# A change to a kernel

A Trainium2 kernel in raw Bass. Each change is traced through the code before it is run; then its result is given, and at the end why.

## The inputs

From the reference program:

~~~python
kernel_name = 'mk_sandwich_d1_jaxref_r4_19a851'
~~~

The reference program's inputs, by name, type and shape:

~~~text
L0_attn_x: float32 [4, 1024, 512]
L0_attn_time_decay: float32 [512]
L0_attn_time_first: float32 [512]
L0_attn_time_mix_k: float32 [1, 1, 512]
L0_attn_time_mix_v: float32 [1, 1, 512]
L0_attn_time_mix_r: float32 [1, 1, 512]
L0_attn_Wk: float32 [512, 512]
L0_attn_Wv: float32 [512, 512]
L0_attn_Wr: float32 [512, 512]
L0_attn_Wo: float32 [512, 512]
L0_ffn_gate_w: float32 [64, 512]
L0_ffn_e_bias: float32 [64]
L0_ffn_w1: float32 [64, 256, 512]
L0_ffn_w2: float32 [64, 512, 256]
L0_ffn_shared_up_w: float32 [1024, 512]
L0_ffn_shared_down_w: float32 [512, 1024]
~~~

## The kernel

This version passes the check below. Parts that the changes do not touch are left out, as marked.

~~~python
import concourse.bass as bass
from concourse import mybir
from contextlib import ExitStack
F32 = mybir.dt.float32
F32R = mybir.dt.float32r
BF16 = mybir.dt.bfloat16
I32 = mybir.dt.int32
U32 = mybir.dt.uint32
ALU = mybir.AluOpType
ACT = mybir.ActivationFunctionType
AX = mybir.AxisListType
P = 128
C = 512
CK = C // P
B, T = 4, 1024
N = B * T
TT = 512
ST = TT // P
NT = N // TT
EPS = 1e-5
NEG_BIG = -1e38
E, GROUPS, TOPG, TOPK = 64, 8, 4, 6
# ... lines 23 to 26 left out
SJ = SH // P
IK = HID // P
ROUTE_SCALE = 2.5
EB, WB = 4, 4
LOWEST = 3e38
ROUTED = 3
RS = 3
FIRST_STEP, LAST_STEP = 2, SJ * (NT - 1 - ROUTED) + 1
# ... lines 35 to 42 left out
def sandwich(nc, t):
    ctx = ExitStack()
    with ctx:
        arena_base = (nc.sbuf_base + 31) // 32 * 32
        places = {"": arena_base}
        def sb(name, shape, dt=F32, over=None):
# ... lines 49 to 51 left out
            if over is None:
# ... lines 53 to 56 left out
            return nc.alloc_sbuf_tensor_at(name, shape, dt, offset=places[name])
        def sem(name):
            return ctx.enter_context(nc.semaphore(name))
        weights = sb("weights", [P, 8, CK * C])
        ffn_w = sb("ffn_w", [P, 8, CK * C], F32R, over="weights")
        mix_ring = sb("mix_ring", [P, RING, TT])
        s_split = sb("s_split", [P, RING, TT], F32R, over="mix_ring")
        rw = sb("rw", [P, CK, TT])
        h_high = sb("h_high", [P, CK, TT], F32R, over="rw")
        h_low = sb("h_low", [P, CK, TT], F32R)
        xin = sb("xin", [P, ST, C])
        xres = sb("xres", [P, ST, C])
        xnd = sb("xnd", [P, CK, TT])
# ... lines 70 to 72 left out
        v_sb = sb("v_sb", [P, CK, TT])
        sr = sb("sr", [P, CK, TT])
        hb = sb("hb", [P, ST, C])
        run_max = sb("run_max", [P, 2, TT + 1])
        state = sb("state", [P, 2, 2, TT + 1])
        wkv = sb("wkv", [P, 12 * TT])
        unit = wkv[:, :].rearrange("p (b s t) -> p b s t", b=2, s=6)
# ... lines 80 to 82 left out
        stats = sb("stats", [P, ST, 6])
        mv = sb("mv", [P, 4, ST, 2])
        rstd = sb("rstd", [P, 4, ST])
        y_sum = sb("y_sum", [P, ST])
        wo_mean = sb("wo_mean", [P, CK])
        offset = sb("offset", [P, 4, ST])
# ... lines 89 to 92 left out
        banks = [ctx.enter_context(nc.psum_tensor(f"bank{g}", [P, 4, 512], F32)) for g in range(2)]
        y_bank = banks[1]
        up_bank, e_up_bank, turn_bank, route_bank = (banks[0][:, b, :] for b in range(4))
        table_bank = e_up_bank[:, 0:2 * E]
        names = """w_loaded0 w_loaded1 w_loaded2 w_loaded3 vec_loaded x_loaded x1_summed x1_stored h_stored
        wo_summed wo_meaned wo_ready decay_ready ident_ready half_ready
        ln1_stats ln1_moments ln1_rstd xn_ready turned xnT_ready shift_ready diff_ready mixed mix_used
        k_ready v_ready r_ready out_used y_ready
        ceiling_ready seeded max_scanned gap_ready boosted lifted carried exped e_times_v r_times_v scanned den_ready num_ready recip_ln recip_ready ns_ready
        resid_ready a_ready rw_ready
        y_squared ln2_rstd ln3_stats ln3_moments ln3_rstd h_ready
        dve_step pool_step
        blank_ready h_blank ysh_blank
        raw_loaded0 raw_loaded1 raw_loaded2 raw_loaded3 ffn_hi ffn_split s_loaded shared_added sd_negated sd_rest0 sd_rest1 sd_split gate_loaded bias_loaded
        number_made number_ready causal_ready ones_ready seen_ready needles_ready
# ... lines 108 to 114 stand in the diff
        def W(j):
            return weights[:, j, :].rearrange("p (k d) -> p k d", k=CK)
        def mix_slot(n):
            return mix_ring[:, n % RING, :]
        def flat(tile):
            return tile[:, :, :].rearrange("p a b -> p (a b)")
        raw = [weights[:, 6, :], weights[:, 7, :]]
        sd_raw = [k_sb[:, :, 2:4, :], v_sb[:, :, :].rearrange("p (a b) t -> p a b t", a=2)]
        blank_rows = flat(hb)[:, C:C + C + E]
        su_hi, su_lo = (ffn_w[:, 2 * n:2 * n + 2, :].rearrange("p a b -> p (a b)") for n in (2, 3))
        su = [w.rearrange("p (k d) -> p k d", k=CK) for w in (su_hi, su_lo)]
        sd_hi, sd_lo = ([ffn_w[:, 2 * q + w, :] for q in range(2)] for w in range(2))
        sd = [[w.rearrange("p (j c) -> p j c", j=SJ // 2) for w in part] for part in (sd_hi, sd_lo)]
        hT_hi, hT_lo, s_hi, s_lo = h_high, h_low, s_split[:, 0:3, :], s_split[:, 3:6, :]
        hT = flat(xnT)[:, 0:CK * TT].rearrange("p (k t) -> p k t", k=CK)
        relu = k_sb[:, 0, 0:2, :]
        square = k_sb[:, 1, 0:2, :]
        youts = [v_sb] * (NT - 2) + [xin, v_sb]
# ... lines 133 to 146 left out
        gather_token = consts[:, 488:488 + EB].bitcast(U32)
        scatter_token = consts[:, 492:492 + EB].bitcast(U32)
        e_gates = consts[:, 496:496 + EB]
        scratch = flat(xnd)
        at = [0]
        def carve(*shape, dt=F32):
# ... lines 153 to 157 left out
            if dt is not F32:
# ... lines 159 to 180 left out
        token_f, blank, token_list = (scratch[:, 640 + n * E:640 + (n + 1) * E] for n in range(3))
        flat_run_max = run_max[:, :, :].rearrange("p a b -> p (a b)")
        state_flat = state[:, :, :, :].rearrange("p a b c -> p (a b c)")
        hot = state_flat[:, 0:ST * TOPK * E].bitcast(BF16).rearrange("p (s k w e) -> p s k w e", s=ST, k=TOPK, w=2)
        at_place = flat(hb)[:, 0:ST * TOPK * CAP // 2].bitcast(BF16).rearrange("p (s k c) -> p s k c", s=ST, k=TOPK)
        halves = [wkv[:, b * CK * HID:(b + 1) * CK * HID] for b in range(6)] + \
                 [state_flat[:, b * CK * HID:(b + 1) * CK * HID] for b in range(2)]
        w1_sb = [w.rearrange("p (k i) -> p k i", k=CK) for w in halves[0::2]]
        w2_sb = [w.rearrange("p (k c) -> p k c", k=IK) for w in halves[1::2]]
        xd_sb = [flat(xres)[:, q * (C + E):(q + 1) * (C + E)] for q in range(EB - 1)] + [scratch[:, 0:C + E]]
        xdT = [flat(xnT)[:, q * C:(q + 1) * C].rearrange("p (k n) -> p k n", k=CK) for q in range(EB)]
        e_hidden = [flat_run_max[:, b * HID:(b + 1) * HID] for b in range(2)]
        e_act = [flat_run_max[:, (2 + b) * HID:(3 + b) * HID].rearrange("p (k n) -> p k n", k=IK) for b in range(2)]
# ... lines 194 to 202 stand in the diff
        gates_by_tile = t["h"][0:N, C:C + E].rearrange("(t s p) e -> t p s e", s=ST, p=P)
        ysh_by_tile = t["ysh"][0:N, :].rearrange("(t s p) c -> t p s c", s=ST, p=P)
        out_by_tile = t["out"].rearrange("(t s p) c -> t p s c", s=ST, p=P)
        def o_slot(k):
            return 3 if k % 2 == 0 else 0
        def y_of(tau):
            return xres if last(tau) else hb
        def x1_of(tau):
            return sr if last(tau) else xres
        def sd_half(q):
            return t["sd"][:, q, :].rearrange("p (a b t) -> p a b t", a=2, b=2)
        def tile_of(ap, tau):
            return ap[bass.ds(tau, 1)].rearrange("o p s c -> p (o s) c")
# ... lines 216 to 226 left out
        def experts_in(k, j):
            step = SJ * (k - ROUTED) + j
            return range(experts_until(step - 1), experts_until(step))
        def shared_bank(k, c):
            return (turn_bank, route_bank)[c % 2] if k <= ROUTED else turn_bank
        def rows_of(k):
            return xres if k <= ROUTED else xin
        def added_shared_before(e):
            return {experts_until(SJ * (k + 1 - ROUTED) - 1) + 2: k for k in range(ROUTED, NT - 2)}.get(e)
# ... lines 236 to 239 left out
        def within(e, ahead):
            return not (isinstance(e, int) and e + ahead >= E)
        def first(n):
            return isinstance(n, int) and n == 0
# ... lines 244 to 248 left out
        def _(sp):
            sp.dma_start(xin[:, :, :], x_by_tile[0]).then_inc(S["x_loaded"], 16)
# ... lines 251 to 255 left out
            sp.dma_start(xin[:, :, :], x_by_tile[1]).then_inc(S["x_loaded"], 16)
            sp.dma_start(flat(gate_w), t["gate"]).then_inc(S["gate_loaded"], 16)
            sp.dma_start(bias_row, t["e_bias"].to_broadcast([P, E])).then_inc(S["bias_loaded"], 16)
            def period(tau, par):
                if has(tau, 2):
                    sp.wait_ge(S["turned"], CK * (tau + 2))
                    sp.dma_start(xin[:, :, :], tile_of(x_by_tile, tau + 2)).then_inc(S["x_loaded"], 16)
                if first(tau):
# ... lines 264 to 281 left out
            def load_h(r):
# ... lines 283 to 285 left out
                sp.dma_start(xin[:, :, :], h_by_tile[r]).then_inc(S["h_loaded"], 16)
            def load_shared_h(k):
                if k == 1:
                    sp.wait_ge(S["h_stored"], 16 * NT)
                elif k == ROUTED + 1:
# ... lines 291 to 293 left out
                sp.dma_start(rows_of(k)[:, :, :], h_by_tile[k]).then_inc(S["s_loaded" if k <= ROUTED else "h_loaded"], 16)
            def load_expert(name, dst, e):
                sp.dma_start(dst[e % WB].rearrange("p k i -> p (k i)"), t[name][e]).then_inc(S[f"{name}_loaded{e % WB}"], 16)
            def store_shared(k):
                sp.wait_ge(S["yout_ready"], ST * (k + 1))
# ... lines 299 to 305 left out
            sp.dma_start(t["ysh"][N:N + P, :], hb[:, 1, :]).then_inc(S["ysh_blank"], 16)
            for k in range(ROUTED, NT):
                sp.dma_start(ysh_by_tile[k], hb[:, 1:2, :].to_broadcast([P, ST, C])).then_inc(S["ysh_blank"], 16)
            periods(sp, period)
            sp.wait_ge(S["rw_ready"], CK * NT)
            for e in range(WB - 1):
# ... lines 312 to 338 left out
            load_expert("w1", w1_sb, WB - 1)
            load_expert("w2", w2_sb, WB - 1)
            store_shared(ROUTED - 1)
            def load_x1(k):
                sp.dma_start(o_x[k], x1_by_tile[k]).then_inc(S[f"x1_loaded{k}"], 16)
            def load_sums(k):
                sp.dma_start(o_y[k], ysh_by_tile[k]).then_inc(S[f"ysh_loaded{k}"], 16)
            def store_out(k):
                sp.wait_ge(S["o_ready"], ST // 2 * (k + 1))
                sp.wait_ge(S["o_added"], ST // 2 * (k + 1))
                sp.dma_start(out_by_tile[k], o_y[k]).then_inc(S["out_stored"], 16)
            sp.wait_ge(S["x1_stored"], 16 * NT)
            sp.wait_ge(S["e_up"], 1)
            load_expert("w1", w1_sb, WB)
            def expert(e):
# ... lines 354 to 362 stand in the diff
                if e in turned_before:
                    load_shared_h(turned_before[e])
# ... lines 365 to 384 stand in the diff
        @block.tensor
        def _(pe):
            even, odd = banks
            def h_transpose(bank, c, rows=xin):
                for s in range(ST):
                    mm = pe.transpose(bank[:, s * P:(s + 1) * P], rows[:, s, c * P:(c + 1) * P], ident[:, :])
                mm.then_inc(S["h_chunk_turned"], 1)
            def logits(bank, k):
                pe.wait_ge(S["h_copied"], CK * (k + 1))
                if k == 6:
                    pe.wait_ge(S["h_lo_ready"], CK * 2 + 3)
                for s in range(ST):
                    for ck in range(CK):
                        mm = pe.matmul(bank[:, s * E:(s + 1) * E], hT[:, ck, s * P:(s + 1) * P], gate_w[:, ck, :],
                                       start=(ck == 0), stop=(ck == CK - 1))
                mm.then_inc(S["logits_done"], 1)
            def places(bank, k):
# ... lines 402 to 405 left out
                if first(k):
# ... lines 407 to 415 left out
            def table_add(r):
                pe.wait_ge(S["hots_ready"], 6 * (r + 1))
                for s in range(ST):
                    for k in range(TOPK):
                        mm = pe.matmul(table_bank, at_place[:, s, k, :], hot[:, s, k, :, :], start=(first(r) and s == 0 and k == 0),
                                       stop=(r == NT - 1 and s == ST - 1 and k == TOPK - 1))
                mm.then_inc(S["tabled"], 1)
            def transposes(bank, tau, *chunks):
                pe.wait_ge(S["xn_ready"], ST * (tau + 1))
                for c in chunks:
                    if not first(tau):
                        pe.wait_ge(S["v_ready"], 4 * (tau - 1) + c + 1)
                    for s in range(ST):
                        mm = pe.transpose(bank[:, c, s * P:(s + 1) * P], xin[:, s, c * P:(c + 1) * P], ident[:, :])
# ... lines 430 to 435 left out
            def output(bank, tau, ck):
                pe.wait_ge(S["rw_ready"], 4 * tau + ck + 1)
                for s in range(ST):
                    mm = pe.matmul(bank[:, s, :], rw[:, ck, s * P:(s + 1) * P], W(3)[:, ck, :], start=(ck == 0), stop=(ck == CK - 1))
# ... lines 440 to 514 left out
            def shared_turn(k, c):
                if k <= ROUTED:
# ... lines 517 to 527 left out
                else:
                    if c == 0:
                        pe.wait_ge(S["h_loaded"], 16 * (NT + k - ROUTED))
# ... lines 531 to 534 left out
            def up(k, j):
                if not (first(k) and j == 0):
# ... lines 537 to 545 left out
            def down(k, j):
                pe.wait_ge(S["s_lo_ready"], SJ * k + j + 1)
                if j == 0:
                    if first(k):
                        pe.wait_ge(S["sd_split"], 1)
                        pe.wait_ge(S["y_ready"], ST * NT)
                    else:
                        pe.wait_ge(S["yout_ready"], ST * k)
                if first(k) and j == SJ // 2:
                    pe.wait_ge(S["sd_split"], 2)
                w_hi, w_lo = (x[j // (SJ // 2)][:, j % (SJ // 2), :] for x in sd)
                for s in range(ST):
                    hi, lo = (x[:, j % 3, s * P:(s + 1) * P] for x in (s_hi, s_lo))
                    pe.matmul(y_bank[:, s, :], hi, w_hi, start=(j == 0), stop=False)
                    pe.matmul(y_bank[:, s, :], hi, w_lo, start=False, stop=False)
                    mm = pe.matmul(y_bank[:, s, :], lo, w_hi, start=False, stop=(j == SJ - 1))
                mm.then_inc(S["down_done"], 1)
            pe.wait_ge(S["ffn_split"], 2)
            def xd_transpose(e):
                q = e % EB
                pe.wait_ge(S[f"xd_loaded{q}"], 16 * (e // EB + 1))
# ... lines 567 to 573 left out
            def e_first(e):
                q = e % EB
                pe.wait_ge(S[f"w1_loaded{e % WB}"], 16 * (e // WB + 1))
# ... lines 577 to 579 left out
                for i in range(IK):
                    for ck in range(CK):
                        mm = pe.matmul(e_up_bank[:, i * CAP:(i + 1) * CAP], w1_sb[e % WB][:, ck, i * P:(i + 1) * P], xdT[q][:, ck, :],
                                       start=(ck == 0), stop=(ck == CK - 1))
                mm.then_inc(S["e_up"], 1)
            def e_second(e):
                b = e % 2
                pe.wait_ge(S[f"w2_loaded{e % WB}"], 16 * (e // WB + 1))
# ... lines 588 to 590 left out
                for i in range(IK):
                    mm = pe.matmul(route_bank, e_act[b][:, i, :], w2_sb[e % WB][:, i, :], start=(i == 0), stop=(i == IK - 1))
                mm.then_inc(S["e_down"], 1)
            def expert(e):
                if e == 0:
                    pe.wait_ge(S["table_ready"], 4)
                    pe.wait_ge(S["placed"], NT)
                    pe.wait_ge(S["h_lo_ready"], CK * (ROUTED + 1))
# ... lines 599 to 601 left out
                if within(e, 2):
                    xd_transpose(e + 2)
                if within(e, 1):
                    e_first(e + 1)
                e_second(e)
            turned = [CK * (ROUTED + 1)]
            def tile(k):
# ... lines 609 to 612 left out
                for j in range(SJ):
# ... lines 614 to 616 left out
                    if k < ROUTED:
# ... lines 618 to 655 left out
                if k == ROUTED - 1:
# ... lines 657 to 660 left out
        def _(act):
            even, odd = banks
            def ln1_normalise(tau):
                act.wait_ge(S["ln1_rstd"], 4 * tau + 4)
                for s in range(ST):
                    act.activation(xin[:, s, :], xin[:, s, :], ACT.Identity, scale=rstd[:, 0, s:s + 1],
                                   bias=offset[:, 0, s:s + 1]).then_inc(S["xn_ready"], 1)
# ... lines 668 to 678 left out
            def v_read(bank, tau, c):
# ... lines 680 to 682 left out
                act.activation(v_sb[:, c, :], bank[:, c, :], ACT.Copy).then_inc(S["v_ready"], 1)
            def r_read(bank, tau, c):
# ... lines 685 to 687 left out
                act.activation(sr[:, c, :], bank[:, c, :], ACT.Sigmoid).then_inc(S["r_ready"], 1)
# ... lines 689 to 703 left out
            def y_squares(bank, tau):
                if last(tau):
                    act.wait_ge(S["mix_used"], 12 * NT)
                elif first(tau):
                    act.wait_ge(S["h_blank"], 16)
                    act.wait_ge(S["ysh_blank"], 16 * (1 + NT - ROUTED))
                elif not (isinstance(tau, int) and tau < 1):
                    act.wait_ge(S["h_stored"], 16 * tau)
                for s in range(ST):
                    act.wait_ge(S["out_used"], 4 * tau + 4)
                    squares = mix_ring[:, s, :] if last(tau) else hb[:, s, :]
                    act.activation(squares, bank[:, s, :], ACT.Square, accum_out=y_sum[:, s:s + 1]).then_inc(S["y_squared"], 1)
            def y_scaled(bank, tau):
# ... lines 717 to 719 left out
                elif not first(tau):
                    act.wait_ge(S["x1_stored"], 16 * tau)
                for s in range(ST):
                    act.activation(x1_of(tau)[:, s, :], bank[:, s, :], ACT.Copy, scale=rstd[:, 1, s:s + 1]).then_inc(S["y_ready"], 1)
            def ln3_normalise(tau):
# ... lines 725 to 727 left out
                for s in range(ST):
                    act.activation(y_of(tau)[:, s, :], x1_of(tau)[:, s, :], ACT.Identity, scale=rstd[:, 2, s:s + 1],
                                   bias=offset[:, 2, s:s + 1]).then_inc(S["h_ready"], 1)
# ... lines 731 to 748 left out
            def h_copy(bank, r, c):
                if not first(r):
# ... lines 751 to 753 left out
                act.activation(hT[:, c, :], bank, ACT.Copy).then_inc(S["h_copied"], 1)
            def h_hi(k, c):
                if first(k):
                    act.wait_ge(S["out_used"], CK * (NT - 1) + c + 1)
                    act.wait_ge(S["h_copied"], c + 1)
                    act.activation(hT_hi[:, c, :], hT[:, c, :], ACT.Copy).then_inc(S["h_hi_ready"], 1)
# ... lines 760 to 763 left out
            def scores(bank, r):
                act.wait_ge(S["logits_done"], r + 1)
                if first(r):
# ... lines 767 to 786 left out
            def period(tau, par):
# ... lines 788 to 804 left out
                if here:
                    recip(tau, 1)
                    if first(tau):
# ... lines 808 to 841 left out
            def hidden(k, j):
                act.wait_ge(S["up_done"], SJ * k + j + 1)
                if first(k) and j == 0:
                    act.wait_ge(S["y_squared"], ST * NT)
                if not (first(k) and j < 2):
                    act.wait_ge(S["square_ready"], SJ * k + j - 1)
                act.activation(relu[:, j % 2, :], up_bank, ACT.Relu).then_inc(S["relu_ready"], 1)
                act.wait_ge(S["relu_ready"], SJ * k + j + 1)
                if not (first(k) and j < 3):
                    act.wait_ge(S["down_done"], SJ * k + j - (2 if j < 2 else 3) + 1)
                act.activation(s_hi[:, j % 3, :], relu[:, j % 2, :], ACT.Square).then_inc(S["s_hi_ready"], 1)
            def yout_read(k):
                act.wait_ge(S["down_done"], SJ * (k + 1))
                if 0 < k <= ROUTED:
                    act.wait_ge(S["ysh_stored"], 16 * k)
                if ROUTED < k < NT - 2:
# ... lines 858 to 865 stand in the diff
                q = e % EB
                act.wait_ge(S["xd_turned"], e + 1)
                if e == 0:
                    act.wait_ge(S["logits_done"], NT)
                if e >= EB:
                    act.wait_ge(S["e_up"], e - EB + 1)
                act.activation(xdT[q].rearrange("p k n -> p (k n)"), turn_bank, ACT.Copy).then_inc(S["xdT_ready"], 1)
            def e_relu(e):
                act.wait_ge(S["e_up"], e + 1)
                if e >= 2:
                    act.wait_ge(S["e_square"], e - 1)
                act.activation(e_hidden[e % 2], e_up_bank[:, 0:HID], ACT.Relu).then_inc(S["e_relu"], 1)
            def e_gate(e):
                q = e % EB
                act.wait_ge(S["e_down"], e + 1)
                act.wait_ge(S["scatter_index"], 2 * e + 2)
                if e >= EB:
                    act.wait_ge(S["added"], 16 * (e - EB + 1))
                act.activation(e_out[q], route_bank, ACT.Copy, scale=e_gates[:, q:q + 1]).then_inc(S["e_gated"], 1)
            def expert(e):
# ... lines 886 to 889 left out
                if within(e, 2):
                    xdT_read(e + 2)
                if within(e, 1):
                    e_relu(e + 1)
                e_gate(e)
            def tile(k):
# ... lines 896 to 899 left out
                for j in range(SJ):
# ... lines 901 to 903 left out
                    if first(k) and j == 0:
# ... lines 905 to 907 left out
                    if first(k) and j == 1:
                        sd_low(1)
                    if k < ROUTED:
# ... lines 911 to 916 left out
                        if n == 4:
                            ln3_normalise(NT - 1)
                        next_hi(*range(CK))
                    else:
                        todo = list(experts_in(k, j))
                        next_hi(0)
                        for e in todo[:1]:
                            expert(e)
                        next_hi(1)
                        for e in todo[1:2]:
                            expert(e)
                        next_hi(2)
                        for e in todo[2:]:
                            expert(e)
# ... lines 931 to 947 stand in the diff
            pool.memset(ident[:, :], 0.0).then_inc(S["ident_ready"], 1)
            pool.memset(neg_half[:, :], -0.5).then_inc(S["half_ready"], 1)
            pool.memset(ceiling[:, :], CEILING).then_inc(S["ceiling_ready"], 1)
            pool.wait_ge(S["ident_ready"], 1)
            pool.affine_select(out=ident[:, :], in_=ident[:, :], compare_op=ALU.not_equal, fill=1.0, base=0,
                               pattern=[[-1, P]], channel_multiplier=1).then_inc(S["ident_ready"], 1)
            pool.wait_ge(S["half_ready"], 1)
            def scale_and_offset(ln, tau):
                w = ln - 1
                pool.wait_ge(S[f"ln{ln}_moments"], ST * (tau + 1))
                pool.sem_inc(S["pool_step"], 1)
                pool.tensor_scalar(rstd[:, w, :], mv[:, w, :, 1], EPS, None, ALU.add).then_inc(S[f"ln{ln}_rstd"], 1)
                pool.tensor_scalar(offset[:, w, :], mv[:, w, :, 0], -1.0, None, ALU.mult).then_inc(S[f"ln{ln}_rstd"], 1)
                pool.wait_ge(S[f"ln{ln}_rstd"], 4 * tau + 2)
                pool.tensor_tensor(rstd[:, w, :], rstd[:, w, :], neg_half[:, :], ALU.pow).then_inc(S[f"ln{ln}_rstd"], 1)
                pool.wait_ge(S[f"ln{ln}_rstd"], 4 * tau + 3)
                pool.tensor_tensor(offset[:, w, :], offset[:, w, :], rstd[:, w, :], ALU.mult).then_inc(S[f"ln{ln}_rstd"], 1)
            def ln2_inv_std(tau):
                pool.wait_ge(S["y_squared"], ST * (tau + 1))
                pool.sem_inc(S["pool_step"], 1)
                pool.tensor_scalar(rstd[:, 1, :], y_sum[:, :], 1.0 / C, EPS, ALU.mult, ALU.add).then_inc(S["ln2_rstd"], 1)
                pool.wait_ge(S["ln2_rstd"], 2 * tau + 1)
                pool.tensor_tensor(rstd[:, 1, :], rstd[:, 1, :], neg_half[:, :], ALU.pow).then_inc(S["ln2_rstd"], 1)
            def add_residual(tau):
                pool.wait_ge(S["y_ready"], ST * (tau + 1))
                pool.dma_start(x1_of(tau)[:, :, :], tile_of(x_by_tile, tau), accum_op=ALU.add).then_inc(S["x1_summed"], 16)
            def sd_rest(q):
                pool.wait_ge(S["sd_negated"], q + 1)
                pool.dma_start(sd_raw[q], sd_half(q), accum_op=ALU.add).then_inc(S[f"sd_rest{q}"], 16)
# ... lines 977 to 987 left out
            pool.memset(hb[:, 1:3, :], 0.0).then_inc(S["blank_ready"], 1)
# ... lines 989 to 1005 left out
            def gather(e):
                q = e % EB
                pool.wait_ge(S["gather_index"], e + 1)
                if e >= EB:
                    pool.wait_ge(S["xd_turned"], e - EB + 1)
                pool.sem_inc(S["pool_step"], 1)
                pool.indirect_dma_start(xd_sb[q], None, t["h"], bass.IndirectOffsetOnAxis(ap=gather_token[:, q:q + 1], axis=0)).then_inc(S[f"xd_loaded{q}"], 16)
            pool.wait_ge(S["x1_stored"], 16 * NT)
            pool.wait_ge(S["h_stored"], 16 * NT)
            pool.wait_ge(S["h_blank"], 16)
            pool.wait_ge(S["gates_stored"], 16 * NT)
            pool.wait_ge(S["h_chunk_turned"], CK * (SHARED_TURN[ROUTED] + 1))
            for e in range(EB):
                gather(e)
# ... lines 1020 to 1030 stand in the diff
                    pool.wait_ge(S["ysh_stored"], 16 * ROUTED)
                    pool.wait_ge(S["ysh_blank"], 16 * (1 + NT - ROUTED))
                else:
                    pool.wait_ge(S["added"], 16 * e)
# ... lines 1035 to 1040 stand in the diff
            for e in range(E):
                expert(e)
            pool.wait_ge(S["added"], 16 * E)
            def add_sums(k):
                pool.wait_ge(S["yout_ready"], ST * (k + 1))
                pool.dma_start(o_y[k], ysh_by_tile[k], accum_op=ALU.add).then_inc(S[f"ysh_loaded{k}"], 16)
# ... lines 1047 to 1061 stand in the diff
                for s in range(ST // 2):
# ... lines 1063 to 1070 stand in the diff
            o_add(NT - 1)
        @block.vector
        def _(dve):
            def negate_decay():
                dve.wait_ge(S["decay_ready"], 1)
                dve.tensor_scalar(vecs[:, NEGW, :], vecs[:, DECAY, :], -1.0, None, ALU.mult).then_inc(S["decay_ready"], 1)
                dve.tensor_scalar(vecs[:, ROOM, :], vecs[:, TF, :], -1.0, CEILING, ALU.mult, ALU.add).then_inc(S["decay_ready"], 1)
            def centre_wo():
                dve.wait_ge(S["w_loaded3"], 16)
                dve.tensor_reduce(wo_mean[:, :], W(3), AX.X, ALU.add).then_inc(S["wo_summed"], 1)
                dve.wait_ge(S["wo_summed"], 1)
                dve.tensor_scalar(wo_mean[:, :], wo_mean[:, :], 1.0 / C, None, ALU.mult).then_inc(S["wo_meaned"], 1)
                dve.wait_ge(S["wo_meaned"], 1)
                dve.sem_inc(S["dve_step"], 1)
                for ck in range(CK):
                    dve.tensor_scalar(W(3)[:, ck, :], W(3)[:, ck, :], wo_mean[:, ck:ck + 1], -1.0, ALU.subtract, ALU.mult).then_inc(S["wo_ready"], 1)
            def moments(ln, src, tau):
                for s in range(ST):
                    dve.bn_stats(stats[:, s, :], src[:, s, :]).then_inc(S[f"ln{ln}_stats"], 1)
                dve.wait_ge(S[f"ln{ln}_stats"], ST * (tau + 1))
                dve.sem_inc(S["dve_step"], 1)
                for s in range(ST):
                    dve.bn_aggr(mv[:, ln - 1, s, :], stats[:, s, :]).then_inc(S[f"ln{ln}_moments"], 1)
            def ln1_moments(tau):
                dve.wait_ge(S["x_loaded"], 16 * (tau + 1))
                moments(1, xin, tau)
# ... lines 1097 to 1105 left out
            def diff(tau, ck):
                dve.wait_ge(S["xnT_ready"], 4 * tau + ck + 1)
                dve.tensor_tensor(xnd[:, ck, :], xnT[:, ck, 1:TT + 1], xnT[:, ck, 0:TT],
                                  ALU.subtract).then_inc(S["diff_ready"], 1)
            def mix(tau, j, ck):
# ... lines 1111 to 1115 left out
                dve.scalar_tensor_tensor(out=mix_slot(n), in0=xnd[:, ck, :], scalar=vecs[:, MK + j, ck:ck + 1],
                                         in1=xnT[:, ck, 0:TT], op0=ALU.mult, op1=ALU.add).then_inc(S["mixed"], 1)
            def gaps(tau, par, c):
# ... lines 1119 to 1129 left out
                dve.tensor_tensor_scan(run_max[:, b, 1:TT + 1], vecs[:, NEGW, c:c + 1].to_broadcast([P, TT]), k_sb[:, par, c, :],
                                       run_max[:, b, 0:1], ALU.add, ALU.max).then_inc(S["max_scanned"], 1)
# ... lines 1132 to 1135 left out
            def scans(tau, par, c):
# ... lines 1137 to 1141 left out
                dve.tensor_tensor(unit[:, b, VE, :], unit[:, b, E2, :], v_sb[:, c, :], ALU.mult).then_inc(S["e_times_v"], 1)
                dve.tensor_tensor_scan(state[:, b, 1, 1:TT + 1], unit[:, b, E1, :], unit[:, b, E2, :], state[:, b, 1, 0:1],
                                       ALU.mult, ALU.add).then_inc(S["scanned"], 1)
                dve.tensor_tensor(unit[:, b, NUM, :], unit[:, b, R, :], v_sb[:, c, :], ALU.mult).then_inc(S["r_times_v"], 1)
                dve.wait_ge(S["scanned"], 2 * u + 1)
                dve.tensor_tensor(unit[:, b, R, :], unit[:, b, R, :], state[:, b, 1, 0:TT], ALU.add).then_inc(S["den_ready"], 1)
                dve.wait_ge(S["e_times_v"], u + 1)
                dve.tensor_tensor_scan(state[:, b, 0, 1:TT + 1], unit[:, b, E1, :], unit[:, b, VE, :], state[:, b, 0, 0:1],
                                       ALU.mult, ALU.add).then_inc(S["scanned"], 1)
                dve.wait_ge(S["r_times_v"], u + 1)
                dve.wait_ge(S["scanned"], 2 * u + 2)
                dve.tensor_tensor(unit[:, b, NUM, :], unit[:, b, NUM, :], state[:, b, 0, 0:TT], ALU.add).then_inc(S["num_ready"], 1)
# ... lines 1154 to 1157 left out
                dve.tensor_tensor(unit[:, b, NUM, :], unit[:, b, NUM, :], sr[:, c, :], ALU.mult).then_inc(S["ns_ready"], 1)
            def refine(tau, c):
# ... lines 1160 to 1162 left out
                dve.tensor_tensor(unit[:, b, R, :], unit[:, b, R, :], unit[:, b, G, :], ALU.mult).then_inc(S["resid_ready"], 1)
                dve.wait_ge(S["ns_ready"], u + 1)
                dve.tensor_tensor(unit[:, b, NUM, :], unit[:, b, NUM, :], unit[:, b, G, :], ALU.mult).then_inc(S["a_ready"], 1)
# ... lines 1166 to 1169 left out
                dve.scalar_tensor_tensor(out=rw[:, c, :], in0=unit[:, b, R, :], scalar=2.0, in1=unit[:, b, NUM, :],
                                         op0=ALU.subtract, op1=ALU.mult).then_inc(S["rw_ready"], 1)
# ... lines 1172 to 1174 left out
            def routing_constants():
# ... lines 1176 to 1180 left out
                dve.tensor_scalar(number_1, number, 1.0, None, ALU.add).then_inc(S["number_ready"], 1)
                dve.tensor_scalar(blank_row, token, float(N + P), None, ALU.add).then_inc(S["number_ready"], 1)
# ... lines 1183 to 1187 left out
            def h_rest(k, c):
                dve.wait_ge(S["h_hi_ready"], CK * k + c + 1)
                whole = hT[:, c, :] if first(k) else shared_bank(k, c)
# ... lines 1191 to 1204 left out
            def groups(r):
                at_step(r, 0)
                dve.wait_ge(S["score_ready"], r + 1)
                if first(r):
# ... lines 1209 to 1211 left out
                step(dve.tensor_tensor(biased, scores_of[r % 2], over(bias_row.rearrange("p (o e) -> p o e", o=1), [ST, E]), ALU.add))
# ... lines 1213 to 1217 left out
                step(dve.tensor_tensor(group_score.rearrange("p s g -> p (s g)"), group_top[:, :, 0], group_top[:, :, 1], ALU.add))
# ... lines 1219 to 1222 left out
                if first(r):
# ... lines 1224 to 1229 left out
            def group_experts(r):
                at_step(r, GROUPED)
                settled()
                step(dve.tensor_scalar(group_floor, group_left, LOWEST, -LOWEST, ALU.is_lt, ALU.mult))
# ... lines 1234 to 1236 left out
                step(dve.tensor_tensor(by_group, by_group, floor, ALU.add))
# ... lines 1238 to 1246 left out
            def experts_chosen(r):
                at_step(r, PICKED)
                settled()
                if not first(r):
# ... lines 1251 to 1253 left out
                step(dve.scalar_tensor_tensor(out=gates, in0=expert_left, scalar=LOWEST, in1=scores_of[r % 2], op0=ALU.is_ge, op1=ALU.mult))
                settled()
                step(dve.tensor_reduce(weight_sum, gates, AX.X, ALU.add))
                settled()
                step(dve.tensor_scalar(weight_sum, weight_sum, 1e-20, None, ALU.add))
# ... lines 1259 to 1261 left out
                dve.scalar_tensor_tensor(out=gates, in0=gates, scalar=ROUTE_SCALE, in1=over(weight_sum.rearrange("p (s o) -> p s o", o=1), [ST, E]),
                                         op0=ALU.mult, op1=ALU.mult).then_inc(S["gates_ready"], 1)
                assert steps["done"] == CHOSEN, steps
            def counted(r, bank):
# ... lines 1266 to 1268 left out
                dve.scalar_tensor_tensor(out=code, in0=pos, scalar=float(E), in1=over(number_1.rearrange("p (o e) -> p o e", o=1), [ST, E]),
                                         op0=ALU.mult, op1=ALU.add).then_inc(S["placed"], 1)
                dve.wait_ge(S["sel_ready"], r + 1)
                step(dve.tensor_reduce(sel_sum, sel.rearrange("p s e -> p e s"), AX.X, ALU.add))
                dve.wait_ge(S["placed"], r + 1)
                step(dve.scalar_tensor_tensor(out=code, in0=expert_left, scalar=LOWEST, in1=code, op0=ALU.is_ge, op1=ALU.mult))
                settled(own=True)
                dve.tensor_tensor(seen, seen, sel_sum, ALU.add).then_inc(S["seen_ready"], 1)
# ... lines 1277 to 1284 left out
            def hots(r):
                at_step(r, COUNTED)
                settled()
                if first(r):
# ... lines 1289 to 1298 left out
                dve.tensor_scalar(chosen, q, token, None, ALU.mult).then_inc(S["hots_ready"], 1)
                dve.wait_ge(S["hots_ready"], 6 * r + 2)
                for s in range(ST):
                    dve.tensor_scalar(q[:, s, :, :], q[:, s, :, :], float(ST * r + s + 1), None, ALU.mult).then_inc(S["hots_ready"], 1)
                assert steps["done"] == STEPS, steps
            def list_tokens():
                dve.wait_ge(S["tabled"], NT)
                first_of, row = table_bank[:, E:2 * E], table_bank[:, 0:E]
                dve.tensor_scalar(token_f, first_of, float(P), None, ALU.mult).then_inc(S["table_ready"], 1)
                dve.tensor_scalar(blank, first_of, 0.0, blank_row, ALU.is_equal, ALU.mult).then_inc(S["table_ready"], 1)
                dve.wait_ge(S["table_ready"], 2)
                dve.tensor_tensor(token_f, token_f, blank, ALU.add).then_inc(S["table_ready"], 1)
                dve.wait_ge(S["table_ready"], 3)
                dve.scalar_tensor_tensor(out=token_list, in0=row, scalar=-float(P), in1=token_f, op0=ALU.add, op1=ALU.add).then_inc(S["table_ready"], 1)
# ... lines 1313 to 1335 left out
            def period(tau, par):
# ... lines 1337 to 1350 left out
                if here:
# ... lines 1352 to 1363 left out
                    if first(tau):
# ... lines 1365 to 1394 left out
            def split(k, j):
                dve.wait_ge(S["relu_ready"], SJ * k + j + 1)
                dve.tensor_tensor(square[:, j % 2, :], relu[:, j % 2, :], relu[:, j % 2, :], ALU.mult).then_inc(S["square_ready"], 1)
                dve.wait_ge(S["square_ready"], SJ * k + j + 1)
                dve.wait_ge(S["s_hi_ready"], SJ * k + j + 1)
                dve.tensor_tensor(s_lo[:, j % 3, :], square[:, j % 2, :], s_hi[:, j % 3, :].bitcast(F32), ALU.subtract).then_inc(S["s_lo_ready"], 1)
            def index_gather(e):
                q = e % EB
                if e >= EB:
                    dve.wait_ge(S["xd_turned"], e - EB + 1)
                    dve.sem_inc(S["dve_step"], 1)
                dve.tensor_copy(gather_token[:, q:q + 1], token_list[:, e:e + 1]).then_inc(S["gather_index"], 1)
            def index_scatter(e):
                q = e % EB
                if e >= EB:
                    dve.wait_ge(S["added"], 16 * (e - EB + 1))
                    dve.sem_inc(S["dve_step"], 1)
                dve.tensor_copy(scatter_token[:, q:q + 1], token_list[:, e:e + 1]).then_inc(S["scatter_index"], 1)
                dve.wait_ge(S["xd_turned"], e + 1)
                dve.tensor_copy(e_gates[:, q:q + 1], xd_sb[q][:, C + e:C + e + 1]).then_inc(S["scatter_index"], 1)
            def e_square(e):
                b = e % 2
                dve.wait_ge(S["e_relu"], e + 1)
                if e >= 2:
                    dve.wait_ge(S["e_down"], e - 1)
                dve.tensor_tensor(e_act[b].rearrange("p k n -> p (k n)"), e_hidden[b], e_hidden[b], ALU.mult).then_inc(S["e_square"], 1)
            def expert(e):
                if e == 0:
                    index_scatter(0)
                    e_square(0)
# ... lines 1425 to 1432 stand in the diff
                        for c in chunks:
                            h_rest(k + 1, c)
                for j in range(SJ):
                    n = SJ * k + j
                    r, i = n // RS + 1, n % RS
                    split(k, j)
                    if k < ROUTED:
                        if i == 1:
                            counted(r - 1, route_bank)
                        next_rest(*range(CK))
                        if i == 0 and r >= 2:
                            group_experts(r - 1)
                            experts_chosen(r - 1)
                        if i == 1:
# ... lines 1447 to 1451 left out
                    else:
                        todo = list(experts_in(k, j))
                        if k == ROUTED and j == 0:
                            list_tokens()
                            for e in range(EB):
                                index_gather(e)
                        next_rest(0)
                        for e in todo[:1]:
                            expert(e)
                        next_rest(1)
                        for e in todo[1:2]:
                            expert(e)
                        next_rest(2)
                        for e in todo[2:]:
                            expert(e)
                        next_rest(3)
                    if k == NT - 1 and j >= SJ - 3:
                        o_moments(j - (SJ - 3))
                    if k == NT - 1 and j >= SJ - 2:
# ... lines 1471 to 1485 stand in the diff
                    dve.wait_ge(S["o_normed"], ST * k + s + 1)
                    dve.tensor_tensor(o_y[k][:, s, :], o_y[k][:, s, :], o_x[k][:, s, :], ALU.add).then_inc(S["o_added"], 1)
            for k in range(NT):
                tile(k)
            for k in range(3, NT):
                o_moments(k)
                o_add(k - 1)
            o_add(NT - 1)
def kernel(**inputs):
    import numpy as _np
    import concourse.bacc as _bacc
    from concourse import mybir as _mybir
    from concourse.bass_utils import run_bass_kernel_spmd as _run
# ... lines 1499 to 1502 left out
    arrays = {
        "x": _np.ascontiguousarray(g["L0_attn_x"].reshape(N, C)),
# ... lines 1505 to 1514 left out
        "w2": _np.ascontiguousarray(g["L0_ffn_w2"].transpose(0, 2, 1).reshape(E, IK, P, C).transpose(0, 2, 1, 3)).reshape(E, P, IK * C),
# ... lines 1516 to 1518 left out
    scratch = {"x1": (N, C), "h": (N + P, C + E), "ysh": (N + P, C)}
    aps.update({n: nc.dram_tensor(n, shape, F32, kind="Internal").ap() for n, shape in scratch.items()})
    aps["out"] = nc.dram_tensor("out", (N, C), F32, kind="ExternalOutput").ap()
    sandwich(nc, aps)
    r = _run(nc, [{f"in_{n}": a for n, a in arrays.items()}], core_ids=[0])
    return r.results[0]["out"].reshape(B, T, C)
~~~

## The check

Each version is built for the chip and then run in the instruction-level simulator with its race detector on. The run must end, and the outputs must be finite and agree with the reference within bounds. A version can fail by a data race, a semaphore race, a deadlock, NaN or inf, wrong values, a read of memory that it has not written, or a refusal by the build. The simulator fills memory that was never written with NaN and refuses most reads of bytes that still belong to an earlier tile.

## Change 1, to the kernel above

~~~diff
--- before.py
+++ after.py
@@ -108,7 +108,7 @@
         h_loaded h_chunk_turned h_copied h_hi_ready h_lo_ready up_done relu_ready square_ready s_hi_ready s_lo_ready down_done
         yout_ready ysh_stored logits_done score_ready sel_ready pos_ready placed route_step gates_ready gates_stored hots_ready tabled table_ready
         gather_index scatter_index xd_turned xdT_ready e_up e_relu e_square e_down e_gated added
-        out_stored ln4_stats ln4_moments ln4_rstd o_joined o_normed o_ready o_added""".split()
+        out_stored ln4_stats ln4_moments ln4_based ln4_rstd o_joined o_normed o_ready o_added""".split()
         names += [f"{n}{q}" for n, b in (("w1_loaded", WB), ("w2_loaded", WB), ("xd_loaded", EB)) for q in range(b)]
         names += [f"{n}{k}" for n in ("ysh_loaded", "x1_loaded") for k in range(NT)]
         S = {n: sem(n) for n in names}
@@ -194,9 +194,9 @@
         e_out = [k_sb[:, q // 2, 2 + q % 2, :] for q in range(EB)]
         def by_row_tile(w):
             return w.rearrange("p (s c) -> p s c", s=ST)
-        o_y = [by_row_tile(wkv[:, n * ST * C:(n + 1) * ST * C]) for n in range(3)] + [by_row_tile(state_flat[:, 0:ST * C])] + \
-              [hT, xres[:, :, :], xin[:, :, :], v_sb[:, :, :]]
-        o_x = [hb[:, :, :], sr[:, :, :], xnd[:, :, :]] + [by_row_tile(weights[:, n, :]) for n in (4, 5, 6, 7, 0)]
+        o_y = [hT, xres[:, :, :], xnd[:, :, :]] + [by_row_tile(weights[:, n, :]) for n in (4, 5, 6)] + [xin[:, :, :], v_sb[:, :, :]]
+        o_x = [hb[:, :, :], sr[:, :, :]] + [by_row_tile(wkv[:, n * ST * C:(n + 1) * ST * C]) for n in range(WB - 1)] + \
+              [by_row_tile(state_flat[:, 0:ST * C]), by_row_tile(weights[:, 7, :]), rw[:, :, :]]
         x_by_tile = t["x"].rearrange("(t s p) c -> t p s c", s=ST, p=P)
         x1_by_tile = t["x1"].rearrange("(t s p) c -> t p s c", s=ST, p=P)
         h_by_tile = t["h"][0:N, 0:C].rearrange("(t s p) c -> t p s c", s=ST, p=P)
@@ -354,9 +354,11 @@
                 if within(e, WB + 1):
                     sp.wait_ge(S["e_up"], e + 2)
                     load_expert("w1", w1_sb, e + WB + 1)
+                sp.wait_ge(S["e_down"], e + 1)
                 if within(e, WB):
-                    sp.wait_ge(S["e_down"], e + 1)
                     load_expert("w2", w2_sb, e + WB)
+                else:
+                    load_x1(2 + e - (E - WB))
             turned_before = {experts_until(SJ * (k - ROUTED) - 1) + 2: k + 1 for k in range(ROUTED + 1, NT - 1)}
             for e in range(E):
                 expert(e)
@@ -365,20 +367,16 @@
                 if e in X1_EARLY:
                     load_x1(X1_EARLY[e])
             sp.wait_ge(S["added"], 16 * E)
-            load_sums(0)
-            load_sums(1)
-            load_x1(2)
-            for k in range(2, NT - 2):
+            for k in range(3):
                 load_sums(k)
+            load_sums(NT - 1)
             sp.wait_ge(S["up_done"], SJ * NT)
-            load_x1(3)
-            load_x1(4)
+            for k in range(3, NT - 2):
+                load_sums(k)
             store_out(0)
-            load_x1(5)
+            load_x1(NT - 2)
             store_out(1)
-            load_x1(6)
-            sp.wait_ge(S["down_done"], SJ * NT)
-            load_x1(7)
+            load_x1(NT - 1)
             for k in range(2, NT):
                 store_out(k)
             sp.wait_ge(S["out_stored"], 16 * NT)
@@ -858,8 +856,6 @@
                     act.wait_ge(S["shared_added"], 16 * (k - ROUTED))
                 if k == NT - 2:
                     act.wait_ge(S["h_chunk_turned"], CK * (SHARED_TURN[NT - 1] + 1))
-                if k == NT - 1:
-                    act.wait_ge(S["shared_added"], 16 * (NT - 2 - ROUTED))
                 for s in range(ST):
                     act.activation(youts[k][:, s, :], y_bank[:, s, :], ACT.Copy).then_inc(S["yout_ready"], 1)
             def xdT_read(e):
@@ -931,17 +927,16 @@
                         next_hi(3)
                     if k == NT - 1 and j >= SJ - 2:
                         o_norm(j - (SJ - 2))
-                if k == NT - 1:
-                    o_norm(2)
-                yout_read(k)
+                if k < NT - 1:
+                    yout_read(k)
             def o_norm(k):
-                act.wait_ge(S["ln4_rstd"], 4 * (k + 1))
+                act.wait_ge(S["ln4_rstd"], 2 * (k + 1))
                 for s in range(ST):
                     act.activation(o_y[k][:, s, :], o_y[k][:, s, :], ACT.Identity, scale=rstd[:, o_slot(k), s:s + 1],
                                    bias=offset[:, o_slot(k), s:s + 1]).then_inc(S["o_normed"], 1)
             for k in range(NT):
                 tile(k)
-            for k in range(3, NT):
+            for k in range(2, NT):
                 o_norm(k)
         @block.gpsimd
         def _(pool):
@@ -1020,11 +1015,12 @@
             def add_shared(k):
                 pool.wait_ge(S["yout_ready"], ST * (k + 1))
                 pool.dma_start(ysh_by_tile[k], youts[k][:, :, :], accum_op=ALU.add).then_inc(S["shared_added"], 16)
-                pool.wait_ge(S["shared_added"], 16 * (k + 1 - ROUTED))
             def expert(e):
                 q = e % EB
-                if within(e, EB):
-                    gather(e + EB)
+                if first(e):
+                    gather(EB)
+                if within(e, EB + 1) and added_shared_before(e - 1) is None:
+                    gather(e + EB + 1)
                 pool.wait_ge(S["e_gated"], e + 1)
                 pool.wait_ge(S["scatter_index"], 2 * e + 2)
                 if first(e):
@@ -1035,6 +1031,8 @@
                 k = added_shared_before(e)
                 if k is not None:
                     add_shared(k)
+                    gather(e + EB + 2)
+                    pool.wait_ge(S["shared_added"], 16 * (k + 1 - ROUTED))
                 pool.sem_inc(S["pool_step"], 1)
                 pool.indirect_dma_start(t["ysh"], bass.IndirectOffsetOnAxis(ap=scatter_token[:, q:q + 1], axis=0), e_out[q], None,
                                         compute_op=ALU.add).then_inc(S["added"], 16)
@@ -1047,15 +1045,10 @@
             add_sums(NT - 2)
             def o_scale(k):
                 w = o_slot(k)
-                pool.wait_ge(S["ln4_moments"], ST * (k + 1))
-                if k >= 2:
-                    pool.wait_ge(S["o_normed"], ST * (k - 1))
+                pool.wait_ge(S["ln4_based"], 2 * k + 2)
                 pool.sem_inc(S["pool_step"], 1)
-                pool.tensor_scalar(rstd[:, w, :], mv[:, w, :, 1], EPS, None, ALU.add).then_inc(S["ln4_rstd"], 1)
-                pool.tensor_scalar(offset[:, w, :], mv[:, w, :, 0], -1.0, None, ALU.mult).then_inc(S["ln4_rstd"], 1)
-                pool.wait_ge(S["ln4_rstd"], 4 * k + 2)
                 pool.tensor_tensor(rstd[:, w, :], rstd[:, w, :], neg_half[:, :], ALU.pow).then_inc(S["ln4_rstd"], 1)
-                pool.wait_ge(S["ln4_rstd"], 4 * k + 3)
+                pool.wait_ge(S["ln4_rstd"], 2 * k + 1)
                 pool.tensor_tensor(offset[:, w, :], offset[:, w, :], rstd[:, w, :], ALU.mult).then_inc(S["ln4_rstd"], 1)
             def o_add(k):
                 pool.wait_ge(S[f"x1_loaded{k}"], 16)
@@ -1063,8 +1056,6 @@
                     pool.wait_ge(S["o_normed"], ST * k + s + 1)
                     pool.tensor_tensor(o_y[k][:, s, :], o_y[k][:, s, :], o_x[k][:, s, :], ALU.add).then_inc(S["o_ready"], 1)
             for k in range(NT):
-                if k == 4:
-                    add_sums(NT - 1)
                 o_scale(k)
                 if k >= 1:
                     o_add(k - 1)
@@ -1425,8 +1416,10 @@
                 if within(e, 1):
                     e_square(e + 1)
                     index_scatter(e + 1)
-                if within(e, EB):
-                    index_gather(e + EB)
+                if e == 0:
+                    index_gather(EB)
+                if within(e, EB + 1):
+                    index_gather(e + EB + 1)
             def tile(k):
                 def next_rest(*chunks):
                     if j == SJ - 1 and has(k, 1):
@@ -1471,15 +1464,24 @@
                         o_add(j - (SJ - 2))
             def o_moments(k):
                 dve.wait_ge(S[f"ysh_loaded{k}"], 16)
+                if k == NT - 1:
+                    dve.wait_ge(S["down_done"], SJ * NT)
+                    for s in range(ST):
+                        dve.tensor_tensor(o_y[k][:, s, :], y_bank[:, s, :], o_y[k][:, s, :], ALU.add).then_inc(S["yout_ready"], 1)
+                    dve.wait_ge(S["yout_ready"], ST * NT)
                 if k >= 1:
                     dve.wait_ge(S["ln4_moments"], ST * k)
                 if k >= 2:
-                    dve.wait_ge(S["ln4_rstd"], 4 * (k - 1))
+                    dve.wait_ge(S["ln4_rstd"], 2 * (k - 1))
                 for s in range(ST):
                     dve.bn_stats(stats[:, s, :], o_y[k][:, s, :]).then_inc(S["ln4_stats"], 1)
                 dve.wait_ge(S["ln4_stats"], ST * (k + 1))
-                for s in range(ST):
-                    dve.bn_aggr(mv[:, o_slot(k), s, :], stats[:, s, :]).then_inc(S["ln4_moments"], 1)
+                w = o_slot(k)
+                for s in range(ST):
+                    dve.bn_aggr(mv[:, w, s, :], stats[:, s, :]).then_inc(S["ln4_moments"], 1)
+                dve.wait_ge(S["ln4_moments"], ST * (k + 1))
+                dve.tensor_scalar(rstd[:, w, :], mv[:, w, :, 1], EPS, None, ALU.add).then_inc(S["ln4_based"], 1)
+                dve.tensor_scalar(offset[:, w, :], mv[:, w, :, 0], -1.0, None, ALU.mult).then_inc(S["ln4_based"], 1)
             def o_add(k):
                 dve.wait_ge(S[f"x1_loaded{k}"], 16)
                 for s in range(ST // 2, ST):
~~~

### Trace

**Step 1. Hunks in order.**
1. Names: adds the semaphore `ln4_based`.
2. `o_y` becomes hT, xres, xnd, weights 4, 5, 6, xin, v_sb. `o_x` becomes hb, sr, three wkv thirds, state_flat[0:2048], weights 7, rw.
3. SP `expert`: `e_down` is waited on every trip; for e >= 60 it loads x1 tile `2 + e - 60`.
4. SP tail: sums 0, 1, 2, 7 load before the `up_done` wait and 3, 4, 5 after it; x1 6 and 7 follow the stores.
5. ACT `yout_read`: the k == NT-1 wait goes.
6. ACT `tile`: no `yout_read(7)`; `o_norm(2)` moves to the final loop; the `ln4_rstd` count is 2 per tile.
7. Pool `add_shared`/`expert`: gathers run one expert further ahead; the `shared_added` wait moves behind `gather(e + EB + 2)`.
8. Pool `o_scale`: two instructions; `add_sums(7)` goes.
9. DVE `expert`: `index_gather` is one further ahead.
10. DVE `o_moments`: adds y_bank into v_sb for k = 7 and writes the rstd and offset bases.

**Step 2. Semaphore and names.** The names list plus 12 slot semaphores and 16 tile semaphores comes to about 150, against the 256 on the core, of which some are reserved. `ln4_based` is incremented by DVE alone, twice per tile.

**Step 3. Do the x1 loads at e = 60..63 land on live expert weights?** `halves` has pieces of CK*HID. The w2 array's `IK * C` row and the e_up width put HID at 256, so a piece is 1024 floats. `w1_sb[q]` and `w2_sb[q]` are pieces 2q and 2q+1: wkv[2048q : 2048(q+1)] for q = 0, 1, 2 and state_flat[0:2048] for q = 3. `o_x[2..5]` are exactly these four regions. At e = 60 the slot is 0; `sp.wait_ge(S["e_down"], 61)` means expert 60's second matmul is complete, and its first came earlier in PE order, matmuls completing in order. Nothing reloads slot 0: within(60, 5) is false, and w2 64 is not loaded. At e = 63, `e_down` 64 frees slot 3. The x1 source was covered earlier by `sp.wait_ge(S["x1_stored"], 16 * NT)`. These regions are free when written.

**Step 4. The sums.** `sp.wait_ge(S["added"], 16 * E)` precedes all of them. Sum 0 goes to hT, where xdT lived; `added` follows e_gated, e_down and e_up, so e_first(63) has read it. Sum 1 goes to xres, holding xd_sb[0..2]; its readers are xd_transpose and the e_gates copy, and pool waits `scatter_index` 2e+2 before each scatter. Sum 2 goes to xnd, holding xd_sb[3] and token_list; the last copies out of token_list are counted by scatter_index as well. Sums 3, 4, 5 take weights 4..6, which are su; `up_done` SJ*NT ends every up matmul. x1 6 and 7 take weights 7 (su_lo) and rw (h_high), also after `up_done`. Nothing lands on weights 0..3, which down(7) still reads.

**Step 5. Sum 7 into v_sb.** yout_read(5) was v_sb's last ACT writer, and add_shared(5) its last reader. Pool waits `shared_added` 48 before a scatter, so `added` 16E follows that. youts[6] is xin, and yout_read(7) no longer runs. The load is therefore ordered. ysh tile 7 was blanked, and only scatters add to it, so v_sb holds the routed sum.

**Step 6. DVE's last addition.** om(7) waits ysh_loaded7 and `down_done` 64, then adds y_bank[:, s, :] to v_sb: one PSUM input and one SBUF input, which the Trainium skill's PSUM page allows. PE writes no bank afterwards, and ACT's yout_read(6) ended before down(7, 0), which waits yout_ready 28. `yout_ready` now has two incrementing engines. Can pool's add_sums(6) wait for 28 be met by DVE? DVE increments only after down_done 64, which needs down(7, 0), which needs 28 ACT increments. The order is fixed, and DVE's own wait for 32 needs all four of its adds.

**Step 7. Reuse of rstd and offset.** The pool wait on `o_normed` is gone, and DVE om(k) now writes the slot that ACT o_norm(k-2) reads. The remaining wait, `ln4_rstd` 2*(k-1), covers only pool's o_scale(k-2). Does anything cover ACT? DVE's order is om(0); om(1), oadd(0); om(2), oadd(1); om(3), oadd(2), and so on. oadd(k-2) stands before om(k), and at s = 3 it waits `o_normed` ST*(k-2)+4. For k = 2 that is 4, all of o_norm(0); for k = 7 it is 24, all of o_norm(5). The hole is closed by `dve.wait_ge(S["o_normed"], ST * k + s + 1)`.

Read after write: pool waits `ln4_based` 2k+2, both bases. The pow makes ln4_rstd 2k+1, waited on, then the multiply makes 2k+2. ACT waits 2(k+1). mv and stats are guarded by ln4_moments and the ln4_rstd wait.

**Step 8. Gather sequence.** Pool issues 0..3, then at e = 0 gathers 4 and 5, at e = 1 gather 6. At a key e it gathers e+5 and then, after add_shared, e+6; the next trip skips that same number because added_shared_before(e) is set. The last regular gather is 63 at e = 58. DVE indexes 0..3, then 4, 5 at e = 0, e+5 afterwards, ending at 63. No number is missed or doubled. The last key is near 46, by a schedule whose defining lines are left out, so e+6 stays under 64.

**Step 9. Overwrite of xd_sb by the earlier gather.** gather(n) waits xd_turned n-3, so the transpose of n-4 is done. The other reader is DVE's e_gates copy in index_scatter(n-4). For n = e+5 that is index_scatter(e+1), directly before index_gather(e+5) in the same trip. gather waits gather_index n+1, incremented by that later DVE copy; VectorE's queue is strict FIFO by the Trainium skill's PSUM page, and a read streamed by an earlier instruction is over once the later one has completed. gather_token[q] is rewritten after xd_turned n-3, by which time gather(n-4) has landed.

**Step 10. Can the longer lookahead deadlock?** Pool at a key e needs DVE expert(e+1), before scatter e. That trip's index_scatter(e+2) needs added 16(e-1), already waited as 16e. ACT e_relu(e+2) follows e_gate(e), which needs added 16(e-3). PE xd_transpose(e+3) needs gather e+3, issued. ACT waits on `shared_added` only in yout_read, at the end of the tile, and a key sits near the tile's start. No cycle. Accumulates into ysh remain serial: scatter e-1 is waited before add_shared, and shared_added before scatter e.

**Step 11. Tail progress.** om(0..2) in tile 7 need sums 0..2, issued before the SP `up_done` wait, so DVE does not hold up the splits. om(3..5) need only `up_done`; x1 6 and 7 need only store_out 0 and 1. om(6) needs add_sums(6), which pool issues before o_scale. X1_EARLY is left out; the old explicit loads 2..7 imply that it supplies 0 and 1.

**Step 12. Weighing.** No fault was met. The riskiest new access is DVE's write of rstd and offset in place of pool, closed by oadd(k-2)'s `o_normed` wait; next is gather(e+5) over xd_sb, closed by gather_index on DVE's FIFO. The forecast is a pass, with some doubt over the left-out schedule lines.

Verdict before the run: it passes the check (chance of passing: 88 in 100).

### Result

The version passed the check. It also gave the right result on a Trainium2 chip.

## Why change 1 passed

A near version failed with a semaphore race:

~~~text
SemaphoreRace: DVE (I-11965) increments semaphore 217:ln4_rstd from 4 to 5 and is not ordered after Pool (I-8542)'s wait for it >= 3, which can be met by Pool (I-8540) (incremented it to 3) and also by this update: on hardware the wait may pass after either.
~~~

From that version to this one:

~~~diff
--- before.py
+++ after.py
@@ -109,5 +109,5 @@
         yout_ready ysh_stored logits_done score_ready sel_ready pos_ready placed route_step gates_ready gates_stored hots_ready tabled table_ready
         gather_index scatter_index xd_turned xdT_ready e_up e_relu e_square e_down e_gated added
-        out_stored ln4_stats ln4_moments ln4_rstd o_joined o_normed o_ready o_added""".split()
+        out_stored ln4_stats ln4_moments ln4_based ln4_rstd o_joined o_normed o_ready o_added""".split()
         names += [f"{n}{q}" for n, b in (("w1_loaded", WB), ("w2_loaded", WB), ("xd_loaded", EB)) for q in range(b)]
         names += [f"{n}{k}" for n in ("ysh_loaded", "x1_loaded") for k in range(NT)]
@@ -931,5 +931,5 @@
                     yout_read(k)
             def o_norm(k):
-                act.wait_ge(S["ln4_rstd"], 4 * (k + 1))
+                act.wait_ge(S["ln4_rstd"], 2 * (k + 1))
                 for s in range(ST):
                     act.activation(o_y[k][:, s, :], o_y[k][:, s, :], ACT.Identity, scale=rstd[:, o_slot(k), s:s + 1],
@@ -1046,8 +1046,8 @@
             def o_scale(k):
                 w = o_slot(k)
-                pool.wait_ge(S["ln4_rstd"], 4 * k + 2)
+                pool.wait_ge(S["ln4_based"], 2 * k + 2)
                 pool.sem_inc(S["pool_step"], 1)
                 pool.tensor_tensor(rstd[:, w, :], rstd[:, w, :], neg_half[:, :], ALU.pow).then_inc(S["ln4_rstd"], 1)
-                pool.wait_ge(S["ln4_rstd"], 4 * k + 3)
+                pool.wait_ge(S["ln4_rstd"], 2 * k + 1)
                 pool.tensor_tensor(offset[:, w, :], offset[:, w, :], rstd[:, w, :], ALU.mult).then_inc(S["ln4_rstd"], 1)
             def o_add(k):
@@ -1473,5 +1473,5 @@
                     dve.wait_ge(S["ln4_moments"], ST * k)
                 if k >= 2:
-                    dve.wait_ge(S["ln4_rstd"], 4 * (k - 1))
+                    dve.wait_ge(S["ln4_rstd"], 2 * (k - 1))
                 for s in range(ST):
                     dve.bn_stats(stats[:, s, :], o_y[k][:, s, :]).then_inc(S["ln4_stats"], 1)
@@ -1481,6 +1481,6 @@
                     dve.bn_aggr(mv[:, w, s, :], stats[:, s, :]).then_inc(S["ln4_moments"], 1)
                 dve.wait_ge(S["ln4_moments"], ST * (k + 1))
-                dve.tensor_scalar(rstd[:, w, :], mv[:, w, :, 1], EPS, None, ALU.add).then_inc(S["ln4_rstd"], 1)
-                dve.tensor_scalar(offset[:, w, :], mv[:, w, :, 0], -1.0, None, ALU.mult).then_inc(S["ln4_rstd"], 1)
+                dve.tensor_scalar(rstd[:, w, :], mv[:, w, :, 1], EPS, None, ALU.add).then_inc(S["ln4_based"], 1)
+                dve.tensor_scalar(offset[:, w, :], mv[:, w, :, 0], -1.0, None, ALU.mult).then_inc(S["ln4_based"], 1)
             def o_add(k):
                 dve.wait_ge(S[f"x1_loaded{k}"], 16)
~~~

The weakest place is the handover of rstd and offset from DVE to Pool to ACT. Where every increment of the semaphore is +1, as here, a wait for a count is safe only if every increment that it does not count is ordered after the wait or after the increments that it counts. The message reports an increment that is ordered after neither.

In the near version DVE's two base writes and Pool's `pow` and multiply all increment `ln4_rstd`. For tile 0, DVE makes it 2, Pool's `pow` makes it 3, and Pool waits `4 * k + 3` = 3 before the multiply. DVE's `o_moments(1)` waits only for `ysh_loaded1` and its own `ln4_moments` and `ln4_stats` counts, none of which Pool's `o_scale(0)` makes, and `o_add(0)` comes after it. Its first base write can therefore supply the 3. The message shows this: DVE's increment from 4 to 5 is not ordered after Pool's wait for 3.

By the same count, ACT's wait for 4 could be met by four DVE increments with no `pow` done (likely, not run).

Here DVE alone increments `ln4_based`, and Pool waits `2 * k + 2`. Pool alone increments `ln4_rstd`: `2 * k + 1` can only be the `pow`, and ACT's `2 * (k + 1)` only the multiply. Slot reuse two tiles later holds because DVE's `o_add(k-2)` has waited for all of `o_norm(k-2)` on `o_normed`. The old kernel had Pool alone write `ln4_rstd`.

The trace in hindsight. Step 7 decided it: the counts 2k+2, 2k+1 and 2(k+1), and `o_normed` 4 for k = 2 and 24 for k = 7, all recount.



Step 2 notes that DVE alone increments `ln4_based`. Step 7 never asks what would happen if DVE and Pool shared `ln4_rstd`, which is the near version's fault. Step 6 does ask it of `yout_ready`.

Some steps lean on left-out lines: HID = 256 in step 3 (`state_flat` holds 2052 floats, so 256 is the largest that fits), the key "near 46" in step 8, the key's place in the tile in step 10, and `X1_EARLY` in step 11. The pass settles these doubts for the simulator run; the chip run gave the right result.

To carry over. When part of a chain moves to another engine, give each engine its own semaphore, or show that every increment that a wait does not count, including those of the next tile, is ordered after that wait or after the increments that it counts.
